# A change to a kernel

A Trainium2 kernel in Tile for eight cores. Each change is traced through the code before it is run; then its result is given, and at the end why.

## The inputs

From the reference program:

~~~python
kernel_name = 'mk_seq_postln_d1_jaxref_r4_2c2746'
_drawn_inputs = setup_float32
def setup_float32(seed: int=0):
    np.random.seed(seed)
    _w = jnp.asarray
    def _L0_attn_setup():
        import jax, jax.numpy as jnp
        import numpy as np
        D_MODEL = 256
        NUM_HEADS = 16
        HEAD_DIM = D_MODEL // NUM_HEADS
        key = jax.random.key(0)
        ks = jax.random.split(key, 5)
        B, S = (4, 512)
        x = jax.random.normal(ks[0], (B, S, D_MODEL), dtype=jnp.float32)
        scale = 1.0 / np.sqrt(D_MODEL)
        qkv_w = jax.random.normal(ks[1], (3 * D_MODEL, D_MODEL), dtype=jnp.float32) * scale
        qkv_b = jnp.zeros((3 * D_MODEL,), dtype=jnp.float32)
        out_w = jax.random.normal(ks[2], (D_MODEL, D_MODEL), dtype=jnp.float32) * scale
        out_b = jnp.zeros((D_MODEL,), dtype=jnp.float32)
        return {'x': x, 'qkv_w': qkv_w, 'qkv_b': qkv_b, 'out_w': out_w, 'out_b': out_b}
    _L0_attn_in = _L0_attn_setup()
    def _L0_ffn_setup():
        import jax, jax.numpy as jnp
        import numpy as np
        B, S, H = (2, 1024, 256)
        E, K, I = (8, 2, 352)
        key = jax.random.key(0)
        ks = jax.random.split(key, 9)
        sc = 0.02
        return {'hidden_states': jax.random.normal(ks[0], (B, S, H), jnp.float32), 'gate_w': jax.random.normal(ks[1], (E, H), jnp.float32) * sc, 'w_gate': jax.random.normal(ks[2], (E, H, I), jnp.float32) * sc, 'w_up': jax.random.normal(ks[3], (E, H, I), jnp.float32) * sc, 'w_down': jax.random.normal(ks[4], (E, I, H), jnp.float32) * sc, 'sw_gate': jax.random.normal(ks[5], (H, I), jnp.float32) * sc, 'sw_up': jax.random.normal(ks[6], (H, I), jnp.float32) * sc, 'sw_down': jax.random.normal(ks[7], (I, H), jnp.float32) * sc, 'shared_gate_w': jax.random.normal(ks[8], (1, H), jnp.float32) * sc}
    _L0_ffn_in = _L0_ffn_setup()
    _d = {'L0_attn_x': _L0_attn_in['x'], 'L0_attn_qkv_w': _L0_attn_in['qkv_w'], 'L0_attn_qkv_b': _L0_attn_in['qkv_b'], 'L0_attn_out_w': _L0_attn_in['out_w'], 'L0_attn_out_b': _L0_attn_in['out_b'], 'L0_ffn_gate_w': _L0_ffn_in['gate_w'], 'L0_ffn_w_gate': _L0_ffn_in['w_gate'], 'L0_ffn_w_up': _L0_ffn_in['w_up'], 'L0_ffn_w_down': _L0_ffn_in['w_down'], 'L0_ffn_sw_gate': _L0_ffn_in['sw_gate'], 'L0_ffn_sw_up': _L0_ffn_in['sw_up'], 'L0_ffn_sw_down': _L0_ffn_in['sw_down'], 'L0_ffn_shared_gate_w': _L0_ffn_in['shared_gate_w']}
    _x0 = _d['L0_attn_x']
    _d['L0_attn_x'] = jax.random.normal(jax.random.fold_in(jax.random.key(0), 1), (8, 1024, 256), dtype=_x0.dtype)
    del _x0
    return _d
def setup_float32(seed=0):
    import zlib
    import numpy as np
    out = dict(_drawn_inputs(seed))
    spreads = {'L0_attn_qkv_b': (0.0, 0.1), 'L0_attn_out_b': (0.0, 0.1)}
    factors = {'L0_ffn_gate_w': 4.616,
     'L0_ffn_w_gate': 4.053,
     'L0_ffn_w_up': 4.014,
     'L0_ffn_w_down': 4.003,
     'L0_ffn_sw_gate': 5.509,
     'L0_ffn_sw_up': 5.466,
     'L0_ffn_sw_down': 5.456,
     'L0_ffn_shared_gate_w': 8.0}
    for name, (base, spread) in spreads.items():
        noise = np.random.default_rng([zlib.crc32(name.encode()), seed]).standard_normal(out[name].shape)
        drawn = base * np.exp(spread * noise) if base else spread * noise
        out[name] = jnp.asarray(drawn.astype(out[name].dtype))
    for name, factor in factors.items():
        out[name] = (out[name] * factor).astype(out[name].dtype)
    return out
def setup_inputs():
    return {k: jnp.asarray(v).astype(jnp.bfloat16) for k, v in setup_float32(0).items()}
~~~

## The kernel

This version passes the check below.

~~~python
import concourse.bass as bass
import concourse.tile as tile
from concourse import mybir
F32 = mybir.dt.float32
BF16 = mybir.dt.bfloat16
AF = mybir.ActivationFunctionType
ALU = mybir.AluOpType
AX = mybir.AxisListType
S = 1024
D = 256
H = 16
E = 8
I = 352
T = 256
NB = S // T
GAMMA = 0.2
def input_shard_spec():
    return {"L0_attn_x": (("core_a", "core_b", "hbm"), None, None)}
def kernel(tc, ins, outs):
    nc = tc.nc
    x_d = ins["L0_attn_x"]
    out_d = outs[0]
    pools = []
    def pool(**kw):
        p = tc.tile_pool(**kw)
        pools.append(p)
        return p.__enter__()
    const = pool(name="const", bufs=1)
    work = pool(name="work", bufs=2)
    psum = pool(name="psum", bufs=1, space=bass.MemoryType.PSUM)
    x_sb = const.tile([128, 8, D], BF16, name="x_sb")
    qkvw = const.tile([128, 6, D], BF16, name="qkvw")
    wo_sb = const.tile([128, 2, D], BF16, name="wo_sb")
    gw_sb = const.tile([16, D], BF16, name="gw_sb")
    qkvb = const.tile([1, 3 * D], BF16, name="qkvb")
    outb = const.tile([1, D], BF16, name="outb")
    nc.vector.memset(gw_sb[:], 0.0)
    nc.sync.dma_start(out=x_sb[:], in_=x_d[0].rearrange("(n p) d -> p n d", p=128))
    nc.scalar.dma_start(out=qkvw[:], in_=ins["L0_attn_qkv_w"].rearrange("(n p) d -> p n d", p=128))
    nc.sync.dma_start(out=qkvb[:], in_=ins["L0_attn_qkv_b"][:].rearrange("(o d) -> o d", o=1))
    nc.sync.dma_start(out=wo_sb[:], in_=ins["L0_attn_out_w"].rearrange("(n p) d -> p n d", p=128))
    nc.sync.dma_start(out=outb[:], in_=ins["L0_attn_out_b"][:].rearrange("(o d) -> o d", o=1))
    nc.sync.dma_start(out=gw_sb[0:8, :], in_=ins["L0_ffn_gate_w"][:, :])
    nc.sync.dma_start(out=gw_sb[8:9, :], in_=ins["L0_ffn_shared_gate_w"][:, :])
    ident = const.tile([128, 128], BF16, name="ident")
    nc.gpsimd.memset(ident[:], 1.0)
    nc.gpsimd.affine_select(
        out=ident[:], in_=ident[:], compare_op=ALU.is_equal, fill=0.0, base=0,
        pattern=[[-1, 128]], channel_multiplier=1,
    )
    sel = const.tile([128, 128], BF16, name="sel")
    nc.vector.memset(sel[:], 0.0)
    for j in range(4):
        nc.vector.memset(sel[32 * j : 32 * j + 16, 32 * j + 16 : 32 * j + 17], -4.0 * GAMMA)
    ones_row = const.tile([1, 512], BF16, name="ones_row")
    nc.vector.memset(ones_row[:], 1.0)
    neghalf = const.tile([128, 4], F32, name="neghalf")
    nc.gpsimd.memset(neghalf[:], -0.5)
    wqT = const.tile([128, 2, H, 32], BF16, name="wqT")
    wkT = const.tile([128, 2, H, 32], BF16, name="wkT")
    nc.gpsimd.memset(wqT[:], 0.0)
    nc.gpsimd.memset(wkT[:], 0.0)
    qb = const.tile([1, H, 32], BF16, name="qb")
    kb = const.tile([1, H, 32], BF16, name="kb")
    nc.vector.memset(qb[:], 0.0)
    nc.vector.memset(kb[:], 0.0)
    nc.vector.memset(kb[:, :, 16:17], 1.0)
    nc.vector.tensor_copy(qb[:, :, 0:16], qkvb[:, 0:D].rearrange("o (h d) -> o h d", d=16))
    nc.vector.tensor_copy(kb[:, :, 0:16], qkvb[:, D : 2 * D].rearrange("o (h d) -> o h d", d=16))
    v_aug = const.tile([128, 8, H, 32], BF16, name="v_aug")
    nc.gpsimd.memset(v_aug[:, :, :, 16:32], 1.0)
    wg = const.tile([128, 2, 9, I], BF16, name="wg")
    wu = const.tile([128, 2, 9, I], BF16, name="wu")
    wd = const.tile([128, 9, 3, D], BF16, name="wd")
    for e in range(9):
        gsrc = ins["L0_ffn_w_gate"][e] if e < 8 else ins["L0_ffn_sw_gate"][:, :]
        usrc = ins["L0_ffn_w_up"][e] if e < 8 else ins["L0_ffn_sw_up"][:, :]
        dsrc = ins["L0_ffn_w_down"][e] if e < 8 else ins["L0_ffn_sw_down"]
        nc.sync.dma_start(out=wg[:, :, e, :], in_=gsrc.rearrange("(k p) i -> p k i", p=128))
        nc.sync.dma_start(out=wu[:, :, e, :], in_=usrc.rearrange("(k p) i -> p k i", p=128))
        nc.sync.dma_start(out=wd[:, e, 0:2, :], in_=dsrc[0:256, :].rearrange("(c p) h -> p c h", p=128))
        nc.sync.dma_start(out=wd[0:96, e, 2, :], in_=dsrc[256:352, :])
    def ps(tag, shape, dt=F32, bufs=1):
        return psum.tile(shape, dt, name=tag, tag=tag, bufs=bufs)
    xT = const.tile([128, 2, S], BF16, name="xT")
    wvT = const.tile([128, 2, D], BF16, name="wvT")
    for kc in range(2):
        t = ps("sc", [128, S], BF16, 2)
        for n in range(8):
            nc.tensor.transpose(t[:, n * 128 : (n + 1) * 128], x_sb[:, n, kc * 128 : (kc + 1) * 128], ident[:])
        (nc.vector.tensor_copy if kc == 0 else nc.scalar.copy)(xT[:, kc, :], t[:])
    for r, (dst, eng) in enumerate(((wqT, nc.vector.tensor_copy), (wkT, nc.scalar.copy), (None, nc.vector.tensor_copy))):
        t = ps("gu", [128, 2, D], BF16, 2)
        for kc in range(2):
            for n in range(2):
                nc.tensor.transpose(
                    t[:, kc, n * 128 : (n + 1) * 128], qkvw[:, 2 * r + n, kc * 128 : (kc + 1) * 128], ident[:]
                )
        if dst is None:
            eng(wvT[:], t[:])
        else:
            eng(dst[:, :, :, 0:16], t[:].rearrange("p k (h d) -> p k h d", d=16))
    qT = [const.tile([128, S], BF16, name=f"qT{g}") for g in range(4)]
    kT = [const.tile([128, S], BF16, name=f"kT{g}") for g in range(4)]
    def qk_group(g):
        for hf in range(2):
            cs = slice(hf * 512, hf * 512 + 512)
            kp = ps("gu", [128, 512], F32, 2)
            for kc in range(2):
                nc.tensor.matmul(
                    kp[:], wkT[:, kc, 4 * g : 4 * g + 4, :].rearrange("p h d -> p (h d)"), xT[:, kc, cs],
                    start=(kc == 0), stop=False,
                )
            nc.tensor.matmul(
                kp[:], kb[:, 4 * g : 4 * g + 4, :].rearrange("p h d -> p (h d)"), ones_row[:], start=False, stop=True
            )
            (nc.scalar.copy if g == 0 else nc.vector.tensor_copy)(kT[g][:, cs], kp[:])
        for hf in range(2):
            cs = slice(hf * 512, hf * 512 + 512)
            qp = ps("gu", [128, 512], F32, 2)
            for kc in range(2):
                nc.tensor.matmul(
                    qp[:], wqT[:, kc, 4 * g : 4 * g + 4, :].rearrange("p h d -> p (h d)"), xT[:, kc, cs],
                    start=(kc == 0), stop=False, skip_group_check=True,
                )
            nc.tensor.matmul(
                qp[:], qb[:, 4 * g : 4 * g + 4, :].rearrange("p h d -> p (h d)"), ones_row[:],
                start=False, stop=False, skip_group_check=True,
            )
            sq = work.tile([128, 512], BF16, name="sq")
            nc.scalar.activation(sq[:], qp[:], AF.Square)
            nc.tensor.matmul(qp[:], sel[:], sq[:], start=False, stop=True, skip_group_check=True)
            nc.vector.tensor_copy(qT[g][:, cs], qp[:])
    def v_proj():
        for n2 in range(4):
            vp = ps("y", [128, 2, D], F32, 1)
            for i in range(2):
                n = 2 * n2 + i
                for kc in range(2):
                    nc.tensor.matmul(
                        vp[:, i, :], xT[:, kc, n * 128 : (n + 1) * 128], wvT[:, kc, :],
                        start=(kc == 0), stop=False,
                    )
                nc.tensor.matmul(vp[:, i, :], ones_row[:, 0:128], qkvb[:, 2 * D : 3 * D], start=False, stop=True)
            nc.vector.tensor_copy(
                v_aug[:, 2 * n2 : 2 * n2 + 2, :, 0:16], vp[:].rearrange("p n (h d) -> p n h d", d=16)
            )
    woT = const.tile([128, 2, D], BF16, name="woT")
    gwT = const.tile([128, 2, 16], BF16, name="gwT")
    def late_weights():
        t = ps("gu", [128, 2, D], BF16, 2)
        for kc in range(2):
            for n in range(2):
                nc.tensor.transpose(
                    t[:, kc, n * 128 : (n + 1) * 128], wo_sb[:, n, kc * 128 : (kc + 1) * 128], ident[:]
                )
        nc.vector.tensor_copy(woT[:], t[:])
        t2 = ps("gu", [128, 2, 16], BF16, 2)
        for kc in range(2):
            nc.tensor.transpose(t2[:, kc, :], gw_sb[:, kc * 128 : (kc + 1) * 128], ident[0:16, 0:16])
        nc.vector.tensor_copy(gwT[:], t2[:])
    NT = T // 128
    KB = 512 // T
    def attention(b, cu):
        q0 = b * T
        for g in range(4):
            if b == 0 and g > 0:
                qk_group(g)
            pv = ps("pv", [128, T], F32, 1)
            for kk in range(8 // KB):
                pts = []
                for jp in range(2):
                    sc = ps("sc", [128, 2, KB, T], F32, 2)
                    for kb_ in range(KB):
                        k0 = (kk * KB + kb_) * 128
                        for jj in range(2):
                            r0 = 32 * (2 * jp + jj)
                            nc.tensor.matmul(
                                sc[:, jj, kb_, :], kT[g][r0 : r0 + 17, k0 : k0 + 128], qT[g][r0 : r0 + 17, q0 : q0 + T],
                                start=True, stop=True,
                            )
                    pt = work.tile([128, 2, KB, T], BF16, name="pt", bufs=8)
                    nc.scalar.activation(pt[:], sc[:], AF.Exp, scale=0.25)
                    pts.append(pt)
                for kb_ in range(KB):
                    kbi = kk * KB + kb_
                    for j in range(4):
                        nc.tensor.matmul(
                            pv[32 * j : 32 * j + 32, :], v_aug[:, kbi, 4 * g + j, :], pts[j // 2][:, j % 2, kb_, :],
                            start=(kbi == 0), stop=(kbi == 7), tile_position=(0, 32 * j),
                        )
            nc.vector.tensor_copy(cu[:, g, :], pv[:])
    def layernorm_stats(r, name):
        st = work.tile([128, NT, 6], F32, name=name + "st")
        mv = work.tile([128, NT, 2], F32, name=name + "mv")
        for i in range(NT):
            nc.vector.bn_stats(st[:, i, :], r[:, i, :])
            nc.vector.bn_aggr(mv[:, i, :], st[:, i, :])
        ve = work.tile([128, NT], F32, name=name + "ve")
        rs = work.tile([128, NT], F32, name=name + "rs")
        nc.gpsimd.tensor_scalar(ve[:], mv[:, :, 1], 1e-5, None, op0=ALU.add)
        nc.gpsimd.tensor_tensor(rs[:], ve[:], neghalf[:, 0:NT], op=ALU.pow)
        return mv, rs
    def post_attention(b, cu):
        x1 = work.tile([128, NT, D], F32, name="x1")
        r = work.tile([128, NT, D], F32, name="r")
        ctxT = work.tile([128, 2, T], BF16, name="ctxT")
        for i in range(NT):
            tp = ps("gu", [128, 4, 4, 32], BF16, 2)
            for g in range(4):
                nc.tensor.transpose(
                    tp[:, g, :, :].rearrange("p h d -> p (h d)"), cu[:, g, i * 128 : (i + 1) * 128], ident[:]
                )
            rec = work.tile([128, H, 1], F32, name="rec")
            tpv = tp[:].rearrange("p g h d -> p (g h) d")
            nc.vector.reciprocal(rec[:], tpv[:, :, 16:17])
            cn = work.tile([128, H, 16], BF16, name="cn")
            nc.vector.tensor_tensor(cn[:], tpv[:, :, 0:16], rec[:].to_broadcast([128, H, 16]), op=ALU.mult)
            tq = ps("gu", [128, 2, 128], BF16, 2)
            for kc in range(2):
                nc.tensor.transpose(
                    tq[:, kc, :], cn[:, 8 * kc : 8 * kc + 8, :].rearrange("p h d -> p (h d)"), ident[:]
                )
            nc.vector.tensor_copy(ctxT[:, :, i * 128 : (i + 1) * 128], tq[:])
        ap = ps("gu", [128, NT, D], F32, 2)
        for i in range(NT):
            for kc in range(2):
                nc.tensor.matmul(
                    ap[:, i, :], ctxT[:, kc, i * 128 : (i + 1) * 128], woT[:, kc, :], start=(kc == 0), stop=False
                )
            nc.tensor.matmul(ap[:, i, :], ones_row[:, 0:128], outb[:], start=False, stop=True)
        nc.vector.tensor_tensor(r[:], ap[:], x_sb[:, b * NT : (b + 1) * NT, :], op=ALU.add)
        mv, rs = layernorm_stats(r, "a")
        x1h = work.tile([128, NT, D], BF16, name="x1h")
        x1l = work.tile([128, NT, D], BF16, name="x1l")
        for i in range(NT):
            nc.vector.tensor_scalar(
                x1[:, i, :], r[:, i, :], mv[:, i, 0:1], rs[:, i : i + 1], op0=ALU.subtract, op1=ALU.mult
            )
        nc.gpsimd.tensor_copy(x1h[:], x1[:])
        nc.gpsimd.tensor_tensor(x1l[:], x1[:], x1h[:], op=ALU.subtract)
        x1T = work.tile([128, 2, T], BF16, name="x1T")
        x1Tl = work.tile([128, 2, T], BF16, name="x1Tl")
        for src, dst in ((x1h, x1T), (x1l, x1Tl)):
            tp = ps("gu", [128, 2, T], BF16, 2)
            for i in range(NT):
                for kc in range(2):
                    nc.tensor.transpose(
                        tp[:, kc, i * 128 : (i + 1) * 128], src[:, i, kc * 128 : (kc + 1) * 128], ident[:]
                    )
            nc.vector.tensor_copy(dst[:], tp[:])
        lp = ps("gu", [128, NT, 16], F32, 2)
        for i in range(NT):
            k = 0
            for src in (x1T, x1Tl):
                for kc in range(2):
                    nc.tensor.matmul(
                        lp[:, i, :], src[:, kc, i * 128 : (i + 1) * 128], gwT[:, kc, :], start=(k == 0), stop=(k == 3)
                    )
                    k += 1
        lg = work.tile([128, NT, 16], F32, name="lg")
        nc.vector.tensor_copy(lg[:], lp[:])
        m8 = work.tile([128, NT, 8], F32, name="m8")
        for i in range(NT):
            nc.vector.max(m8[:, i, :], lg[:, i, 0:8])
        ex = work.tile([128, NT, 8], F32, name="ex")
        mk = work.tile([128, NT, 8], F32, name="mk")
        nc.vector.tensor_tensor(ex[:], lg[:, :, 0:8], m8[:, :, 0:1].to_broadcast([128, NT, 8]), op=ALU.subtract)
        nc.vector.tensor_tensor(mk[:], lg[:, :, 0:8], m8[:, :, 1:2].to_broadcast([128, NT, 8]), op=ALU.is_ge)
        nc.scalar.activation(ex[:], ex[:], AF.Exp)
        th = work.tile([128, NT, 1], F32, name="th")
        nc.scalar.activation(th[:], lg[:, :, 8:9], AF.Tanh, scale=0.5)
        nc.vector.tensor_tensor(ex[:], ex[:], mk[:], op=ALU.mult)
        sm = work.tile([128, NT, 1], F32, name="sm")
        nc.vector.reduce_sum(sm[:], ex[:], axis=AX.X)
        nc.vector.tensor_scalar(sm[:], sm[:], 2.0, None, op0=ALU.mult)
        nc.vector.reciprocal(sm[:], sm[:])
        cw = work.tile([128, NT, 9], BF16, name="cw")
        nc.vector.tensor_tensor(cw[:, :, 0:8], ex[:], sm[:].to_broadcast([128, NT, 8]), op=ALU.mult)
        nc.vector.tensor_scalar(cw[:, :, 8:9], th[:], 0.25, 0.25, op0=ALU.mult, op1=ALU.add)
        cB = work.tile([128, 9, T], BF16, name="cB")
        per = 512 // T
        for e0 in range(0, 9, per):
            es = list(range(e0, min(9, e0 + per)))
            bp = ps("gu", [128, per, T], F32, 2)
            for k, e in enumerate(es):
                for i in range(NT):
                    nc.tensor.matmul(
                        bp[:, k, i * 128 : (i + 1) * 128], cw[:, i, e : e + 1].to_broadcast([128, 128]), ident[:],
                        start=True, stop=True,
                    )
            nc.vector.tensor_copy(cB[:, e0 : e0 + len(es), :], bp[:, 0 : len(es), :])
        xe = work.tile([128, 9, 2, T], BF16, name="xe")
        for e in range(9):
            nc.gpsimd.tensor_tensor(
                xe[:, e, :, :], x1T[:], cB[:, e : e + 1, :].to_broadcast([128, 2, T]), op=ALU.mult
            )
        return x1, x1T, xe
    def ffn(b, x1, x1T, xe):
        y = ps("y", [128, NT, D], F32, 1)
        first = True
        for e in range(9):
            for c in range(3):
                n = 128 if c < 2 else 96
                gu = ps("gu", [128, 2, T], F32, 2)
                for kc in range(2):
                    nc.tensor.matmul(
                        gu[:n, 0, :], wg[:, kc, e, c * 128 : c * 128 + n], x1T[:, kc, :], start=(kc == 0), stop=(kc == 1)
                    )
                for kc in range(2):
                    nc.tensor.matmul(
                        gu[:n, 1, :], wu[:, kc, e, c * 128 : c * 128 + n], xe[:, e, kc, :],
                        start=(kc == 0), stop=(kc == 1),
                    )
                th = work.tile([128, T], BF16, name="th_", bufs=3)
                a = work.tile([128, T], BF16, name="a_", bufs=3)
                h = work.tile([128, T], BF16, name="h_", bufs=3)
                nc.scalar.activation(th[:n], gu[:n, 0, :], AF.Tanh, scale=0.5)
                nc.vector.scalar_tensor_tensor(a[:n], th[:n], 1.0, gu[:n, 0, :], op0=ALU.add, op1=ALU.mult)
                nc.vector.tensor_tensor(h[:n], a[:n], gu[:n, 1, :], op=ALU.mult)
                last = e == 8 and c == 2
                for i in range(NT):
                    nc.tensor.matmul(
                        y[:, i, :], h[:n, i * 128 : (i + 1) * 128], wd[:n, e, c, :],
                        start=(first and i == 0), stop=last, skip_group_check=True,
                    )
                first = False
        r = work.tile([128, NT, D], F32, name="r2")
        nc.vector.tensor_tensor(r[:], y[:], x1[:], op=ALU.add)
        mv, rs = layernorm_stats(r, "f")
        o = const.tile([128, NT, D], BF16, name=f"o{b}")
        for i in range(NT):
            nc.vector.tensor_scalar(
                o[:, i, :], r[:, i, :], mv[:, i, 0:1], rs[:, i : i + 1], op0=ALU.subtract, op1=ALU.mult
            )
        every = const.tile([128, 8, NT * D], BF16, name=f"every{b}")
        with tc.collective(replica_groups=[list(range(8))], shared_outs=[every[:]], sems=1) as cc:
            (recv,) = cc.sems
            cc.remote_dma_broadcast_einops(
                every[:], o[:].rearrange("p n d -> p (n d)"), remote_sem=recv, repeat="R p f -> S p R f"
            )
            cc.wait_inc(recv, 16, acquire=[every[:]])
        for i in range(NT):
            nc.sync.dma_start(
                out=out_d[:, b * T + i * 128 : b * T + (i + 1) * 128, :].rearrange("r p d -> p r d"),
                in_=every[:].rearrange("p r (n d) -> p r n d", n=NT)[:, :, i, :],
            )
    qk_group(0)
    v_proj()
    for b in range(NB):
        cu = work.tile([128, 4, T], BF16, name="cu")
        attention(b, cu)
        if b == 0:
            late_weights()
        st = post_attention(b, cu)
        ffn(b, *st)
    for p in reversed(pools):
        p.__exit__(None, None, None)
~~~

## The check

Each version is built for the chip and then run in the instruction-level simulator with its race detector on. The run must end, and the outputs must be finite and agree with the reference within bounds. A version can fail by a data race, a semaphore race, a deadlock, NaN or inf, wrong values, a read of memory that it has not written, or a refusal by the build. The simulator fills memory that was never written with NaN and refuses most reads of bytes that still belong to an earlier tile. Tile gives a tile its slot at its first write; tiles of one tag take their slots in the order in which the code first writes them, while other ready work may be reordered; a deadlock over slots is found when the kernel is built.

## Change 1, to the kernel above

~~~diff
--- before.py
+++ after.py
@@ -11,8 +11,7 @@
 H = 16
 E = 8
 I = 352
-T = 256
-NB = S // T
+BLOCKS = [256, 256, 256, 128, 128]
 GAMMA = 0.2
 def input_shard_spec():
     return {"L0_attn_x": (("core_a", "core_b", "hbm"), None, None)}
@@ -80,17 +79,29 @@
         nc.sync.dma_start(out=wu[:, :, e, :], in_=usrc.rearrange("(k p) i -> p k i", p=128))
         nc.sync.dma_start(out=wd[:, e, 0:2, :], in_=dsrc[0:256, :].rearrange("(c p) h -> p c h", p=128))
         nc.sync.dma_start(out=wd[0:96, e, 2, :], in_=dsrc[256:352, :])
+    man = tc.manual_schedule(engines={mybir.EngineType.PE, mybir.EngineType.Activation, mybir.EngineType.DVE})
+    man.__enter__()
+    in_tail = [False]
+    flip = [0]
     def ps(tag, shape, dt=F32, bufs=1):
         return psum.tile(shape, dt, name=tag, tag=tag, bufs=bufs)
+    def ms(shape, dt=F32):
+        if in_tail[0]:
+            flip[0] += 1
+            if flip[0] % 2:
+                return ps("sc", shape, dt, 2)
+        return ps("m", shape, dt, 3)
     xT = const.tile([128, 2, S], BF16, name="xT")
     wvT = const.tile([128, 2, D], BF16, name="wvT")
     for kc in range(2):
         t = ps("sc", [128, S], BF16, 2)
         for n in range(8):
             nc.tensor.transpose(t[:, n * 128 : (n + 1) * 128], x_sb[:, n, kc * 128 : (kc + 1) * 128], ident[:])
-        (nc.vector.tensor_copy if kc == 0 else nc.scalar.copy)(xT[:, kc, :], t[:])
+        for hf in range(2):
+            cs = slice(hf * 512, hf * 512 + 512)
+            (nc.vector.tensor_copy if hf == 0 else nc.scalar.copy)(xT[:, kc, cs], t[:, cs])
     for r, (dst, eng) in enumerate(((wqT, nc.vector.tensor_copy), (wkT, nc.scalar.copy), (None, nc.vector.tensor_copy))):
-        t = ps("gu", [128, 2, D], BF16, 2)
+        t = ps("m", [128, 2, D], BF16, 3)
         for kc in range(2):
             for n in range(2):
                 nc.tensor.transpose(
@@ -102,38 +113,49 @@
             eng(dst[:, :, :, 0:16], t[:].rearrange("p k (h d) -> p k h d", d=16))
     qT = [const.tile([128, S], BF16, name=f"qT{g}") for g in range(4)]
     kT = [const.tile([128, S], BF16, name=f"kT{g}") for g in range(4)]
+    kz = [const.tile([128, S], BF16, name=f"kz{h}") for h in range(H)]
+    for h in range(H):
+        nc.gpsimd.memset(kz[h][:], 0.0)
+    def proj(p, w, b, g, cs, last):
+        for kc in range(2):
+            nc.tensor.matmul(
+                p[:], w[:, kc, 4 * g : 4 * g + 4, :].rearrange("p h d -> p (h d)"), xT[:, kc, cs],
+                start=(kc == 0), stop=False, skip_group_check=True,
+            )
+        nc.tensor.matmul(
+            p[:], b[:, 4 * g : 4 * g + 4, :].rearrange("p h d -> p (h d)"), ones_row[:],
+            start=False, stop=last, skip_group_check=True,
+        )
     def qk_group(g):
-        for hf in range(2):
-            cs = slice(hf * 512, hf * 512 + 512)
-            kp = ps("gu", [128, 512], F32, 2)
-            for kc in range(2):
-                nc.tensor.matmul(
-                    kp[:], wkT[:, kc, 4 * g : 4 * g + 4, :].rearrange("p h d -> p (h d)"), xT[:, kc, cs],
-                    start=(kc == 0), stop=False,
-                )
-            nc.tensor.matmul(
-                kp[:], kb[:, 4 * g : 4 * g + 4, :].rearrange("p h d -> p (h d)"), ones_row[:], start=False, stop=True
-            )
-            (nc.scalar.copy if g == 0 else nc.vector.tensor_copy)(kT[g][:, cs], kp[:])
-        for hf in range(2):
-            cs = slice(hf * 512, hf * 512 + 512)
-            qp = ps("gu", [128, 512], F32, 2)
-            for kc in range(2):
-                nc.tensor.matmul(
-                    qp[:], wqT[:, kc, 4 * g : 4 * g + 4, :].rearrange("p h d -> p (h d)"), xT[:, kc, cs],
-                    start=(kc == 0), stop=False, skip_group_check=True,
-                )
-            nc.tensor.matmul(
-                qp[:], qb[:, 4 * g : 4 * g + 4, :].rearrange("p h d -> p (h d)"), ones_row[:],
-                start=False, stop=False, skip_group_check=True,
-            )
-            sq = work.tile([128, 512], BF16, name="sq")
-            nc.scalar.activation(sq[:], qp[:], AF.Square)
-            nc.tensor.matmul(qp[:], sel[:], sq[:], start=False, stop=True, skip_group_check=True)
-            nc.vector.tensor_copy(qT[g][:, cs], qp[:])
+        cs = [slice(hf * 512, hf * 512 + 512) for hf in range(2)]
+        kp = ps("m", [128, 512], F32, 3)
+        proj(kp, wkT, kb, g, cs[0], True)
+        qp = [None, None]
+        qp[0] = ps("m", [128, 512], F32, 3)
+        proj(qp[0], wqT, qb, g, cs[0], False)
+        yield
+        (nc.scalar.copy if g == 0 else nc.vector.tensor_copy)(kT[g][:, cs[0]], kp[:])
+        sq = work.tile([128, 512], BF16, name="sq")
+        nc.scalar.activation(sq[:], qp[0][:], AF.Square)
+        kp = ps("m", [128, 512], F32, 3)
+        proj(kp, wkT, kb, g, cs[1], True)
+        yield
+        nc.tensor.matmul(qp[0][:], sel[:], sq[:], start=False, stop=True, skip_group_check=True)
+        (nc.scalar.copy if g == 0 else nc.vector.tensor_copy)(kT[g][:, cs[1]], kp[:])
+        for j in range(4):
+            nc.sync.dma_start(out=kz[4 * g + j][32 * j : 32 * j + 32, :], in_=kT[g][32 * j : 32 * j + 32, :])
+        qp[1] = ps("m", [128, 512], F32, 3)
+        proj(qp[1], wqT, qb, g, cs[1], False)
+        nc.vector.tensor_copy(qT[g][:, cs[0]], qp[0][:])
+        yield
+        sq = work.tile([128, 512], BF16, name="sq")
+        nc.scalar.activation(sq[:], qp[1][:], AF.Square)
+        yield
+        nc.tensor.matmul(qp[1][:], sel[:], sq[:], start=False, stop=True, skip_group_check=True)
+        nc.vector.tensor_copy(qT[g][:, cs[1]], qp[1][:])
     def v_proj():
         for n2 in range(4):
-            vp = ps("y", [128, 2, D], F32, 1)
+            vp = ps("m", [128, 2, D], F32, 3)
             for i in range(2):
                 n = 2 * n2 + i
                 for kc in range(2):
@@ -145,52 +167,23 @@
             nc.vector.tensor_copy(
                 v_aug[:, 2 * n2 : 2 * n2 + 2, :, 0:16], vp[:].rearrange("p n (h d) -> p n h d", d=16)
             )
+            yield
     woT = const.tile([128, 2, D], BF16, name="woT")
     gwT = const.tile([128, 2, 16], BF16, name="gwT")
     def late_weights():
-        t = ps("gu", [128, 2, D], BF16, 2)
+        t = ps("m", [128, 2, D], BF16, 3)
         for kc in range(2):
             for n in range(2):
                 nc.tensor.transpose(
                     t[:, kc, n * 128 : (n + 1) * 128], wo_sb[:, n, kc * 128 : (kc + 1) * 128], ident[:]
                 )
         nc.vector.tensor_copy(woT[:], t[:])
-        t2 = ps("gu", [128, 2, 16], BF16, 2)
+        yield
+        t2 = ps("m", [128, 2, 16], BF16, 3)
         for kc in range(2):
             nc.tensor.transpose(t2[:, kc, :], gw_sb[:, kc * 128 : (kc + 1) * 128], ident[0:16, 0:16])
         nc.vector.tensor_copy(gwT[:], t2[:])
-    NT = T // 128
-    KB = 512 // T
-    def attention(b, cu):
-        q0 = b * T
-        for g in range(4):
-            if b == 0 and g > 0:
-                qk_group(g)
-            pv = ps("pv", [128, T], F32, 1)
-            for kk in range(8 // KB):
-                pts = []
-                for jp in range(2):
-                    sc = ps("sc", [128, 2, KB, T], F32, 2)
-                    for kb_ in range(KB):
-                        k0 = (kk * KB + kb_) * 128
-                        for jj in range(2):
-                            r0 = 32 * (2 * jp + jj)
-                            nc.tensor.matmul(
-                                sc[:, jj, kb_, :], kT[g][r0 : r0 + 17, k0 : k0 + 128], qT[g][r0 : r0 + 17, q0 : q0 + T],
-                                start=True, stop=True,
-                            )
-                    pt = work.tile([128, 2, KB, T], BF16, name="pt", bufs=8)
-                    nc.scalar.activation(pt[:], sc[:], AF.Exp, scale=0.25)
-                    pts.append(pt)
-                for kb_ in range(KB):
-                    kbi = kk * KB + kb_
-                    for j in range(4):
-                        nc.tensor.matmul(
-                            pv[32 * j : 32 * j + 32, :], v_aug[:, kbi, 4 * g + j, :], pts[j // 2][:, j % 2, kb_, :],
-                            start=(kbi == 0), stop=(kbi == 7), tile_position=(0, 32 * j),
-                        )
-            nc.vector.tensor_copy(cu[:, g, :], pv[:])
-    def layernorm_stats(r, name):
+    def layernorm_stats(r, NT, name):
         st = work.tile([128, NT, 6], F32, name=name + "st")
         mv = work.tile([128, NT, 2], F32, name=name + "mv")
         for i in range(NT):
@@ -201,55 +194,50 @@
         nc.gpsimd.tensor_scalar(ve[:], mv[:, :, 1], 1e-5, None, op0=ALU.add)
         nc.gpsimd.tensor_tensor(rs[:], ve[:], neghalf[:, 0:NT], op=ALU.pow)
         return mv, rs
-    def post_attention(b, cu):
+    def post_attention(b, q0, T, cn, res):
+        NT = T // 128
         x1 = work.tile([128, NT, D], F32, name="x1")
         r = work.tile([128, NT, D], F32, name="r")
         ctxT = work.tile([128, 2, T], BF16, name="ctxT")
-        for i in range(NT):
-            tp = ps("gu", [128, 4, 4, 32], BF16, 2)
-            for g in range(4):
-                nc.tensor.transpose(
-                    tp[:, g, :, :].rearrange("p h d -> p (h d)"), cu[:, g, i * 128 : (i + 1) * 128], ident[:]
-                )
-            rec = work.tile([128, H, 1], F32, name="rec")
-            tpv = tp[:].rearrange("p g h d -> p (g h) d")
-            nc.vector.reciprocal(rec[:], tpv[:, :, 16:17])
-            cn = work.tile([128, H, 16], BF16, name="cn")
-            nc.vector.tensor_tensor(cn[:], tpv[:, :, 0:16], rec[:].to_broadcast([128, H, 16]), op=ALU.mult)
-            tq = ps("gu", [128, 2, 128], BF16, 2)
+        tq = ms([128, 2, T], BF16)
+        for i in range(NT):
             for kc in range(2):
                 nc.tensor.transpose(
-                    tq[:, kc, :], cn[:, 8 * kc : 8 * kc + 8, :].rearrange("p h d -> p (h d)"), ident[:]
+                    tq[:, kc, i * 128 : (i + 1) * 128], cn[:, i, 8 * kc : 8 * kc + 8, :].rearrange("p h d -> p (h d)"), ident[:]
                 )
-            nc.vector.tensor_copy(ctxT[:, :, i * 128 : (i + 1) * 128], tq[:])
-        ap = ps("gu", [128, NT, D], F32, 2)
+        nc.vector.tensor_copy(ctxT[:], tq[:])
+        yield
+        ap = ms([128, NT, D], F32)
         for i in range(NT):
             for kc in range(2):
                 nc.tensor.matmul(
                     ap[:, i, :], ctxT[:, kc, i * 128 : (i + 1) * 128], woT[:, kc, :], start=(kc == 0), stop=False
                 )
             nc.tensor.matmul(ap[:, i, :], ones_row[:, 0:128], outb[:], start=False, stop=True)
-        nc.vector.tensor_tensor(r[:], ap[:], x_sb[:, b * NT : (b + 1) * NT, :], op=ALU.add)
-        mv, rs = layernorm_stats(r, "a")
+        nc.vector.tensor_tensor(r[:], ap[:], x_sb[:, q0 // 128 : q0 // 128 + NT, :], op=ALU.add)
+        mv, rs = layernorm_stats(r, NT, "a")
+        yield
         x1h = work.tile([128, NT, D], BF16, name="x1h")
         x1l = work.tile([128, NT, D], BF16, name="x1l")
         for i in range(NT):
             nc.vector.tensor_scalar(
                 x1[:, i, :], r[:, i, :], mv[:, i, 0:1], rs[:, i : i + 1], op0=ALU.subtract, op1=ALU.mult
             )
-        nc.gpsimd.tensor_copy(x1h[:], x1[:])
+        nc.vector.tensor_copy(x1h[:], x1[:])
         nc.gpsimd.tensor_tensor(x1l[:], x1[:], x1h[:], op=ALU.subtract)
+        yield
         x1T = work.tile([128, 2, T], BF16, name="x1T")
         x1Tl = work.tile([128, 2, T], BF16, name="x1Tl")
         for src, dst in ((x1h, x1T), (x1l, x1Tl)):
-            tp = ps("gu", [128, 2, T], BF16, 2)
+            tp = ms([128, 2, T], BF16)
             for i in range(NT):
                 for kc in range(2):
                     nc.tensor.transpose(
                         tp[:, kc, i * 128 : (i + 1) * 128], src[:, i, kc * 128 : (kc + 1) * 128], ident[:]
                     )
             nc.vector.tensor_copy(dst[:], tp[:])
-        lp = ps("gu", [128, NT, 16], F32, 2)
+            yield
+        lp = ms([128, NT, 16], F32)
         for i in range(NT):
             k = 0
             for src in (x1T, x1Tl):
@@ -267,9 +255,11 @@
         mk = work.tile([128, NT, 8], F32, name="mk")
         nc.vector.tensor_tensor(ex[:], lg[:, :, 0:8], m8[:, :, 0:1].to_broadcast([128, NT, 8]), op=ALU.subtract)
         nc.vector.tensor_tensor(mk[:], lg[:, :, 0:8], m8[:, :, 1:2].to_broadcast([128, NT, 8]), op=ALU.is_ge)
+        yield
         nc.scalar.activation(ex[:], ex[:], AF.Exp)
         th = work.tile([128, NT, 1], F32, name="th")
         nc.scalar.activation(th[:], lg[:, :, 8:9], AF.Tanh, scale=0.5)
+        yield
         nc.vector.tensor_tensor(ex[:], ex[:], mk[:], op=ALU.mult)
         sm = work.tile([128, NT, 1], F32, name="sm")
         nc.vector.reduce_sum(sm[:], ex[:], axis=AX.X)
@@ -278,62 +268,83 @@
         cw = work.tile([128, NT, 9], BF16, name="cw")
         nc.vector.tensor_tensor(cw[:, :, 0:8], ex[:], sm[:].to_broadcast([128, NT, 8]), op=ALU.mult)
         nc.vector.tensor_scalar(cw[:, :, 8:9], th[:], 0.25, 0.25, op0=ALU.mult, op1=ALU.add)
-        cB = work.tile([128, 9, T], BF16, name="cB")
+        cB = work.tile([128, 9, T], BF16, name="cB", bufs=1)
+        xe = work.tile([128, 9, 2, T], BF16, name="xe")
         per = 512 // T
-        for e0 in range(0, 9, per):
-            es = list(range(e0, min(9, e0 + per)))
-            bp = ps("gu", [128, per, T], F32, 2)
-            for k, e in enumerate(es):
-                for i in range(NT):
-                    nc.tensor.matmul(
-                        bp[:, k, i * 128 : (i + 1) * 128], cw[:, i, e : e + 1].to_broadcast([128, 128]), ident[:],
-                        start=True, stop=True,
-                    )
-            nc.vector.tensor_copy(cB[:, e0 : e0 + len(es), :], bp[:, 0 : len(es), :])
-        xe = work.tile([128, 9, 2, T], BF16, name="xe")
-        for e in range(9):
-            nc.gpsimd.tensor_tensor(
-                xe[:, e, :, :], x1T[:], cB[:, e : e + 1, :].to_broadcast([128, 2, T]), op=ALU.mult
-            )
-        return x1, x1T, xe
-    def ffn(b, x1, x1T, xe):
-        y = ps("y", [128, NT, D], F32, 1)
-        first = True
-        for e in range(9):
-            for c in range(3):
-                n = 128 if c < 2 else 96
-                gu = ps("gu", [128, 2, T], F32, 2)
-                for kc in range(2):
-                    nc.tensor.matmul(
-                        gu[:n, 0, :], wg[:, kc, e, c * 128 : c * 128 + n], x1T[:, kc, :], start=(kc == 0), stop=(kc == 1)
-                    )
-                for kc in range(2):
-                    nc.tensor.matmul(
-                        gu[:n, 1, :], wu[:, kc, e, c * 128 : c * 128 + n], xe[:, e, kc, :],
-                        start=(kc == 0), stop=(kc == 1),
-                    )
+        prev = None
+        for e0 in range(0, 9 + per, per):
+            if e0 < 9:
+                es = list(range(e0, min(9, e0 + per)))
+                bp = ms([128, per, T], F32)
+                for k, e in enumerate(es):
+                    for i in range(NT):
+                        nc.tensor.matmul(
+                            bp[:, k, i * 128 : (i + 1) * 128], cw[:, i, e : e + 1].to_broadcast([128, 128]), ident[:],
+                            start=True, stop=True,
+                        )
+            if prev is not None:
+                pes, pbp = prev
+                nc.vector.tensor_copy(cB[:, pes[0] : pes[0] + len(pes), :], pbp[:, 0 : len(pes), :])
+                for e in pes:
+                    nc.gpsimd.tensor_tensor(
+                        xe[:, e, :, :], x1T[:], cB[:, e : e + 1, :].to_broadcast([128, 2, T]), op=ALU.mult
+                    )
+            prev = (es, bp)
+            yield
+        res.append((x1, x1T, xe))
+    def ffn(b, q0, T, res):
+        NT = T // 128
+        x1, x1T, xe = res[0]
+        y = ms([128, NT, D], F32)
+        units = [(e, c) for e in range(9) for c in range(3)]
+        n = len(units)
+        gus, hs = {}, {}
+        for k in range(n + 2):
+            if 1 <= k <= n:
+                e, c = units[k - 1]
+                m = 128 if c < 2 else 96
+                gu = gus.pop(k - 1)
                 th = work.tile([128, T], BF16, name="th_", bufs=3)
                 a = work.tile([128, T], BF16, name="a_", bufs=3)
                 h = work.tile([128, T], BF16, name="h_", bufs=3)
-                nc.scalar.activation(th[:n], gu[:n, 0, :], AF.Tanh, scale=0.5)
-                nc.vector.scalar_tensor_tensor(a[:n], th[:n], 1.0, gu[:n, 0, :], op0=ALU.add, op1=ALU.mult)
-                nc.vector.tensor_tensor(h[:n], a[:n], gu[:n, 1, :], op=ALU.mult)
-                last = e == 8 and c == 2
+                nc.scalar.activation(th[:m], gu[:m, 0, :], AF.Tanh, scale=0.5)
+                nc.vector.scalar_tensor_tensor(a[:m], th[:m], 1.0, gu[:m, 0, :], op0=ALU.add, op1=ALU.mult)
+                nc.vector.tensor_tensor(h[:m], a[:m], gu[:m, 1, :], op=ALU.mult)
+                hs[k - 1] = h
+            if k < n:
+                e, c = units[k]
+                m = 128 if c < 2 else 96
+                gu = ms([128, 2, T], F32)
+                for kc in range(2):
+                    nc.tensor.matmul(
+                        gu[:m, 0, :], wg[:, kc, e, c * 128 : c * 128 + m], x1T[:, kc, :], start=(kc == 0), stop=(kc == 1)
+                    )
+                for kc in range(2):
+                    nc.tensor.matmul(
+                        gu[:m, 1, :], wu[:, kc, e, c * 128 : c * 128 + m], xe[:, e, kc, :],
+                        start=(kc == 0), stop=(kc == 1),
+                    )
+                gus[k] = gu
+            if k >= 2:
+                e, c = units[k - 2]
+                m = 128 if c < 2 else 96
+                h = hs.pop(k - 2)
                 for i in range(NT):
                     nc.tensor.matmul(
-                        y[:, i, :], h[:n, i * 128 : (i + 1) * 128], wd[:n, e, c, :],
-                        start=(first and i == 0), stop=last, skip_group_check=True,
-                    )
-                first = False
+                        y[:, i, :], h[:m, i * 128 : (i + 1) * 128], wd[:m, e, c, :],
+                        start=(k == 2 and i == 0), stop=(k == n + 1), skip_group_check=True,
+                    )
+            yield
         r = work.tile([128, NT, D], F32, name="r2")
         nc.vector.tensor_tensor(r[:], y[:], x1[:], op=ALU.add)
-        mv, rs = layernorm_stats(r, "f")
-        o = const.tile([128, NT, D], BF16, name=f"o{b}")
+        mv, rs = layernorm_stats(r, NT, "f")
+        yield
+        o = work.tile([128, NT, D], BF16, name="o")
         for i in range(NT):
             nc.vector.tensor_scalar(
                 o[:, i, :], r[:, i, :], mv[:, i, 0:1], rs[:, i : i + 1], op0=ALU.subtract, op1=ALU.mult
             )
-        every = const.tile([128, 8, NT * D], BF16, name=f"every{b}")
+        every = work.tile([128, 8, NT * D], BF16, name="every")
         with tc.collective(replica_groups=[list(range(8))], shared_outs=[every[:]], sems=1) as cc:
             (recv,) = cc.sems
             cc.remote_dma_broadcast_einops(
@@ -342,17 +353,110 @@
             cc.wait_inc(recv, 16, acquire=[every[:]])
         for i in range(NT):
             nc.sync.dma_start(
-                out=out_d[:, b * T + i * 128 : b * T + (i + 1) * 128, :].rearrange("r p d -> p r d"),
+                out=out_d[:, q0 + i * 128 : q0 + (i + 1) * 128, :].rearrange("r p d -> p r d"),
                 in_=every[:].rearrange("p r (n d) -> p r n d", n=NT)[:, :, i, :],
             )
-    qk_group(0)
-    v_proj()
-    for b in range(NB):
-        cu = work.tile([128, 4, T], BF16, name="cu")
-        attention(b, cu)
-        if b == 0:
-            late_weights()
-        st = post_attention(b, cu)
-        ffn(b, *st)
+    banks = []
+    q0 = 0
+    for b, T in enumerate(BLOCKS):
+        KB = 512 // T
+        for g in range(4):
+            for kk in range(8 // KB):
+                for j in range(4):
+                    banks.append((b, q0, T, KB, g, kk, j))
+        q0 += T
+    PER = 2
+    steps = [banks[i : i + PER] for i in range(0, len(banks), PER)]
+    scs, pts = {}, {}
+    def emit_qk(s):
+        sc = ps("sc", [128, PER, 512], F32, 2)
+        for u in range(max(bk[3] for bk in steps[s])):
+            for n, (b, q0, T, KB, g, kk, j) in enumerate(steps[s]):
+                k0 = (kk * KB + u) * 128
+                o = sc[:, n, u * T : (u + 1) * T]
+                if b == 0:
+                    rows = slice(32 * j, 32 * j + 17)
+                    nc.tensor.matmul(o, kT[g][rows, k0 : k0 + 128], qT[g][rows, q0 : q0 + T], start=True, stop=True)
+                else:
+                    nc.tensor.matmul(o, kz[4 * g + j][:, k0 : k0 + 128], qT[g][:, q0 : q0 + T], start=True, stop=True)
+        scs[s] = sc
+    pvs, cns = {}, {}
+    done_blocks = []
+    def emit_pv(s):
+        pt = pts.pop(s)
+        for n, (b, q0, T, KB, g, kk, j) in enumerate(steps[s]):
+            NT = T // 128
+            if (b, g) not in pvs:
+                pvs[b, g] = ps("pv", [128, NT, 4, 17], F32, 1)
+            if b not in cns:
+                cns[b] = work.tile([128, NT, H, 16], BF16, name="cn", bufs=3)
+            pv = pvs[b, g]
+            for u in range(KB):
+                for i in range(NT):
+                    nc.tensor.matmul(
+                        pv[:, i, j, :], pt[:, n, u * T + i * 128 : u * T + i * 128 + 128],
+                        v_aug[:, kk * KB + u, 4 * g + j, 0:17],
+                        start=(kk == 0 and u == 0 and i == 0 and j == 0),
+                        stop=(kk == 8 // KB - 1 and u == KB - 1), skip_group_check=True,
+                    )
+            if kk == 8 // KB - 1 and j == 3:
+                rec = work.tile([128, NT, 4, 1], F32, name="rec")
+                nc.vector.reciprocal(rec[:], pv[:, :, :, 16:17])
+                nc.vector.tensor_tensor(
+                    cns[b][:, :, 4 * g : 4 * g + 4, :], pv[:, :, :, 0:16], rec[:].to_broadcast([128, NT, 4, 16]),
+                    op=ALU.mult,
+                )
+                if g == 3:
+                    done_blocks.append((b, q0, T))
+    def run_all(gen):
+        for _ in gen:
+            pass
+    run_all(qk_group(0))
+    vgen = v_proj()
+    side = [vgen, qk_group(1), qk_group(2), qk_group(3), late_weights()]
+    posts, ffns = [], []
+    def advance(gens, n=1):
+        while gens and n:
+            n -= 1
+            try:
+                next(gens[0])
+            except StopIteration:
+                gens.pop(0)
+    def fillers():
+        while done_blocks and len(ffns) < 2:
+            b, q0, T = done_blocks.pop(0)
+            res = []
+            posts.append(post_attention(b, q0, T, cns[b], res))
+            ffns.append([b, q0, T, res, None])
+        advance(posts)
+        if ffns and (ffns[0][4] is not None or ffns[0][3]):
+            f = ffns[0]
+            if f[4] is None:
+                f[4] = ffn(*f[:4])
+            try:
+                next(f[4])
+            except StopIteration:
+                ffns.pop(0)
+    emit_qk(0)
+    emit_qk(1)
+    next(vgen)
+    for s in range(len(steps)):
+        pt = work.tile([128, PER, 512], BF16, name="pt", bufs=6)
+        nc.scalar.activation(pt[:], scs.pop(s)[:], AF.Exp, scale=0.25)
+        pts[s] = pt
+        if s + 2 < len(steps):
+            emit_qk(s + 2)
+        if s < 3:
+            advance(side, 2)
+        elif side:
+            advance(side)
+        if s >= 1:
+            emit_pv(s - 1)
+        fillers()
+    emit_pv(len(steps) - 1)
+    in_tail[0] = True
+    while posts or ffns or done_blocks:
+        fillers()
+    man.__exit__(None, None, None)
     for p in reversed(pools):
         p.__exit__(None, None, None)
~~~

### Trace

1. The diff, hunk by hunk.
 - `BLOCKS = [256, 256, 256, 128, 128]` replaces T and NB.
 - `tc.manual_schedule` covers PE, Activation and DVE; `ms` picks PSUM tag "m" (3 slots), or "sc" and "m" in turn in the tail.
 - The xT copy is split by halves between VectorE and ScalarE.
 - New `kz[h]`: memset on GpSimd, 32 rows filled by DMA from kT. `qk_group`, `v_proj` and `late_weights` become generators.
 - `post_attention` and `ffn` become generators; bp and ffn are software-pipelined; cB has one slot.
 - `o` and `every` move from const to work with two slots.
 - A step driver replaces `attention`; PV gives [query, 17] per head, accumulated in one bank; cn is taken straight from PSUM.

2. PSUM space. "sc" is [128, 2, 512] F32, two banks by two slots, 4. "m" takes 3. "pv" is [128, 2, 4, 17] F32, 544 bytes, 1 bank. The total is 8 of 8, so it fits.

3. SBUF in bytes per partition, rounded up to 32.
 - Const: inputs 10752; ident, sel, ones_row, neghalf 1568; wqT and wkT 4096; qb and kb 2048; v_aug 8192; wg and wu 25344; wd 13824; xT and wvT 5120; qT and kT 16384; kz 32768; woT and gwT 1088. Sum 121184.
 - Work: sq 2048; statistics 640; x1, r, ctxT, x1h, x1l, x1T, x1Tl 18432; router tiles 896; cB 4608; xe 18432; th_, a_, h_ 4608; r2 4096; o 2048; every 16384; pt 12288; cn 3072; rec 64. Sum 87616.
 - The total is 208800. The Trainium skill's SBUF page leaves about 208 KiB. It fits with about 4,000 to spare.

4. The xT halves: t is [128, 1024] BF16, 2 KiB, one bank, read by VectorE and ScalarE. Could they collide? Both access one tile, and Tile serializes two engines on one bank within a tensor. Closed.

5. Are projections emitted before their readers? Each `next` counts one. `vgen` gets one before the loop, two at s=0, and its fourth and its end at s=1. `emit_pv(0)` comes after that, at s=1. `qk_group(1)` takes 5 calls, two at s=2 and ending at s=5; its first reader is step 8, emitted by `emit_qk(s + 2)` at s=6. Group 2 ends at s=10 and is read from s=14; group 3 ends at s=15 and is read from s=22. `late_weights` ends at s=17, before the first post at s=32. The order holds.

6. kz. Rows 32j to 32j+31 come from kT after both half copies; the others are zero from the memset. kT rows 17 to 31 are zero because wkT and kb are padded with zeros. Every row of qT is written by the copy of qp. A 128-row product therefore equals the 17-row one. First use is step 32, emitted at s=30; memset, DMA and matmul share the tile, so dependencies order them.

7. QK banks. `o = sc[:, n, u * T : (u + 1) * T]` puts n=0 and n=1 in separate banks. In block 0 the row tiles of j=0 and j=1 write different banks; u=0 and u=1 of one bank use the same row tile. Each block has 64 or 32 entries, so no step mixes blocks. The row-tile collision of the PSUM page does not arise.

8. PV. `start=(kk == 0 and u == 0 and i == 0 and j == 0)` occurs once per (b, g), first in that bank. The Trainium skill's PSUM page says this clears the bits of the whole bank and quadrants written; later heads and i=1 find clear bits in their own 17 columns and overwrite, then accumulate. pt has keys on partitions and v_aug block `kk * KB + u` matches k0. Column 16 is the ones column, hence the denominator. A group ends at the end of a step, and its VectorE reads precede the next group's pv. The y tile uses the same single-start idiom. Values hold.

9. Slots of "m" in steady state. Post 0 takes 14 calls, s=32 to 45; ffn 0 takes 31, s=45 to 75. Post 1 begins at s=64, so they overlap. An ordinary post tile is read in the same segment, so y, gu(k) and that tile make three. At s=71 bp1 and then gu(26) are written, so y, bp1 and gu(26) fill the tag. At s=72 bp2 is written before the bp1 copy is emitted. Does the PE wait for ever? The bp1 copy is next on VectorE, needs only bp1 and the cB slot, and not bp2. It frees bp1, then bp2 proceeds. Post 3 beside ffn 2 at s=120 repeats this with y, gu(10) and bp1. Per-engine order leaves no cycle.

10. Slots in the tail. A dangerous case would be y and gu(k) both in "sc" when a post tile also asks for "sc", since its VectorE copy precedes the read of gu(k). Run the counter: ffn 2 has made call 19 (k=18) at s=127, so k=19 to 26 use flips 1 to 8. Post 4's tq is flip 9, "sc"; y of ffn 3 is flip 10, "m". gu(0) is flip 11, "sc"; ap is 12, "m"; gu(1) is 13, "sc"; gu(2) is 14, "m". The next tp is 15, "sc", with gu(2) in "m". bp1, bp2 and bp3 are flips 22, 24 and 26, "m", where y also sits, three slots, while gu is in "sc"; bp3 waits only for bp1, which is already copied. ffn 4's y is flip 45, "sc", with no post beside it, and a gu is read before the next is allocated. No cycle.

11. bp loop ends. per=2 gives e0 = 0 to 10, so the last trip handles expert 8; per=4 gives 0, 4, 8, 12, likewise. All nine xe entries are written before `res.append`. The limit `len(ffns) < 2` keeps two blocks in flight, so two slots of x1, x1T and xe suffice.

12. `every` with two slots: block 2 reuses block 0's bytes, which peers write remotely. Could a peer write while the output DMA of block 0 still reads? `shared_outs=[every[:]]` names the tile to the collective, and a collective has ready signals that its peers wait for. The tile's first write comes only when its slot is free, after those DMAs. That interlock is the builder's and is not printed; nothing printed defeats it. Block 4 uses a smaller shape in the larger slot on every core alike. `o` is a tracked source of the send.

13. Operands: `reciprocal` and the cn multiply each read one PSUM tensor; GpSimd touches only SBUF; PV outputs are F32. The widest matmul is 512 columns. All are legal.

14. Forecast: no fault is established. The riskiest new accesses are the reused `every` slot, closed by `shared_outs` and the slot release, and bp2 at a full "m" tag, closed by the independent bp1 copy on VectorE. A pass is expected.

Verdict before the run: it passes the check (chance of passing: 77 in 100).

### Result

The version passed the check.

## Why change 1 passed

A near version deadlocked:

~~~text
concourse.bass_interp.DeadlockException: Deadlock detected!
Tile x1_3980 (needed by I-4028, InstTensorScalarPtr from kernel.py::223) is waiting for a slot of tag 'x1' (without tag= or offset=, a tile's tag is its name) of pool 'work' (bufs=2); all of that tag's slots are held by x1_2793, x1_3395.
If the tiles on a line above must be live at the same time, raise bufs= for their tag or give some of them another tag.
Core 0, ins I-4029, InstTensorCopy from kernel.py::226 deadlocked waiting for instruction I-4028, InstTensorScalarPtr from kernel.py::223 to complete in instruction I-4029
[cut]
~~~

From that version to this one:

~~~diff
--- before.py
+++ after.py
@@ -390,5 +390,5 @@
                 pvs[b, g] = ps("pv", [128, NT, 4, 17], F32, 1)
             if b not in cns:
-                cns[b] = work.tile([128, NT, H, 16], BF16, name="cn")
+                cns[b] = work.tile([128, NT, H, 16], BF16, name="cn", bufs=3)
             pv = pvs[b, g]
             for u in range(KB):
@@ -424,5 +424,5 @@
                 gens.pop(0)
     def fillers():
-        while done_blocks:
+        while done_blocks and len(ffns) < 2:
             b, q0, T = done_blocks.pop(0)
             res = []
~~~

The riskiest place is the fixed VectorE order laid down by `tc.manual_schedule` together with two-slot work tags. Each block's x1 is written inside `post_attention` and read last in `ffn` by `nc.vector.tensor_tensor(r[:], y[:], x1[:], op=ALU.add)`. If a third block's post code is emitted before the first block's ffn has emitted that read, the third x1 write stands ahead of the read on VectorE while it needs the slot that the read would free.

`while done_blocks and len(ffns) < 2:` prevents this. An entry leaves `ffns` only at `StopIteration`, after the whole ffn has been emitted, so at most two blocks own x1, x1T and xe.

The near version had `while done_blocks:`. Its message says a third x1, needed by I-4028, an InstTensorScalarPtr, waits for a slot of tag 'x1' with bufs=2, both held. That instruction is likely the `nc.vector.tensor_scalar` writing `x1[:, i, :]`; the InstTensorCopy I-4029 behind it is likely `nc.vector.tensor_copy(x1h[:], x1[:])`.

Holding a finished block back keeps its cn alive longer, and `bufs=3` on "cn" allows for that. With these blocks only block 4 is held, in the tail until the ffn of block 2 has been emitted, and no later step writes a cn, so the printed order does not appear to need the third slot. Whether two cn slots would block was not run.

On a chip. No chip run of this version is shown, and a pass in the simulator leaves that open.

The trace in hindsight. The forecast was right, and step 11 decided it: it names `len(ffns) < 2` and the two slots of x1, x1T and xe. It gives the limit one sentence and does not follow the VectorE order that would deadlock without it, and the last step ranks other places as riskiest.

The trace counts the bytes of cn's three slots but does not examine their lifetimes, though the limit lengthens the life of block 4's cn.

The pass settles the doubts in steps 9, 10 and 12 for this checker: the full "m" tag, the alternating tail slots and the reused `every` slot build and run. Step 12 rested on builder behaviour that the code does not print.

To carry over. When a change interleaves generators under a fixed engine order, count how many blocks can hold a slot of each work tag at once, and check that the read freeing the oldest slot is emitted before the write that needs it.
